# A change to a kernel

A Trainium2 kernel in Tile for eight cores. Each change is traced through the code before it is run; then its result is given, and at the end why.

## The inputs

From the reference program:

~~~python
kernel_name = 'mk_macaron_d1_jaxref_r8_150ebf'
_drawn_inputs = setup_float32
def setup_float32(seed: int=0):
    np.random.seed(seed)
    _w = jnp.asarray
    def _L0_attn_setup():
        import jax, jax.numpy as jnp
        import numpy as np
        B, S, E = (2, 512, 128)
        H = 16
        W = 32
        def _chunk3(x):
            prev = jnp.pad(x[:, :-1], ((0, 0), (1, 0), (0, 0), (0, 0), (0, 0)))
            nxt = jnp.pad(x[:, 1:], ((0, 0), (0, 1), (0, 0), (0, 0), (0, 0)))
            return jnp.stack([prev, x, nxt], axis=-1)
        key = jax.random.key(0)
        ks = jax.random.split(key, 4)
        hs = jax.random.normal(ks[0], (B, S, E), jnp.float32)
        def lin(k):
            kw, kb = jax.random.split(k)
            return (jax.random.normal(kw, (E, E), jnp.float32) * 0.02, jax.random.normal(kb, (E,), jnp.float32) * 0.02)
        Wq, bq = lin(ks[1])
        Wk, bk = lin(ks[2])
        Wv, bv = lin(ks[3])
        return {'hidden_states': hs, 'Wq': Wq, 'bq': bq, 'Wk': Wk, 'bk': bk, 'Wv': Wv, 'bv': bv}
    _L0_attn_in = _L0_attn_setup()
    def _L0_ffn_setup():
        import jax, jax.numpy as jnp
        import numpy as np
        D_MODEL = 128
        N_EXPERTS = 8
        TOP_K = 2
        HIDDEN = 4 * D_MODEL
        key = jax.random.key(0)
        ks = jax.random.split(key, 6)
        B, S = (2, 256)
        x = jax.random.normal(ks[0], (B, S, D_MODEL), dtype=jnp.float32)
        shared_w1 = jax.random.normal(ks[1], (HIDDEN, D_MODEL), dtype=jnp.float32) * 0.02
        shared_w2 = jax.random.normal(ks[2], (D_MODEL, HIDDEN), dtype=jnp.float32) * 0.02
        experts_w1 = jax.random.normal(ks[3], (N_EXPERTS, HIDDEN, D_MODEL), dtype=jnp.float32) * 0.02
        experts_w2 = jax.random.normal(ks[4], (N_EXPERTS, D_MODEL, HIDDEN), dtype=jnp.float32) * 0.02
        gate_w = jax.random.normal(ks[5], (N_EXPERTS, D_MODEL), dtype=jnp.float32) * 0.02
        return {'x': x, 'shared_w1': shared_w1, 'shared_w2': shared_w2, 'experts_w1': experts_w1, 'experts_w2': experts_w2, 'gate_w': gate_w}
    _L0_ffn_in = _L0_ffn_setup()
    _d = {'L0_attn_hidden_states': _L0_attn_in['hidden_states'], 'L0_attn_Wq': _L0_attn_in['Wq'], 'L0_attn_bq': _L0_attn_in['bq'], 'L0_attn_Wk': _L0_attn_in['Wk'], 'L0_attn_bk': _L0_attn_in['bk'], 'L0_attn_Wv': _L0_attn_in['Wv'], 'L0_attn_bv': _L0_attn_in['bv'], 'L0_ffn_shared_w1': _L0_ffn_in['shared_w1'], 'L0_ffn_shared_w2': _L0_ffn_in['shared_w2'], 'L0_ffn_experts_w1': _L0_ffn_in['experts_w1'], 'L0_ffn_experts_w2': _L0_ffn_in['experts_w2'], 'L0_ffn_gate_w': _L0_ffn_in['gate_w']}
    _x0 = _d['L0_attn_hidden_states']
    _d['L0_attn_hidden_states'] = jax.random.normal(jax.random.fold_in(jax.random.key(0), 1), (2, 1024, 128), dtype=_x0.dtype)
    del _x0
    return _d
def setup_float32(seed=0):
    import zlib
    import numpy as np
    out = dict(_drawn_inputs(seed))
    spreads = {}
    factors = {'L0_attn_Wq': 8.0,
     'L0_attn_bq': 26.34,
     'L0_attn_Wk': 8.0,
     'L0_attn_bk': 64.0,
     'L0_attn_bv': 2.703}
    for name, (base, spread) in spreads.items():
        noise = np.random.default_rng([zlib.crc32(name.encode()), seed]).standard_normal(out[name].shape)
        drawn = base * np.exp(spread * noise) if base else spread * noise
        out[name] = jnp.asarray(drawn.astype(out[name].dtype))
    for name, factor in factors.items():
        out[name] = (out[name] * factor).astype(out[name].dtype)
    return out
def setup_inputs():
    return {k: jnp.asarray(v).astype(jnp.bfloat16) for k, v in setup_float32(0).items()}
~~~

## The kernel

This version passes the check below.

~~~python
from itertools import count, cycle
import numpy as np
import ml_dtypes
from concourse import bass, mybir
BF = mybir.dt.bfloat16
F32 = mybir.dt.float32
ALU = mybir.AluOpType
ACTF = mybir.ActivationFunctionType
AX = mybir.AxisListType
ENG = mybir.EngineType
NEG = -1.0e30
EPS = 1e-5
SCALE = float(1.0 / np.sqrt(8.0))
CH = {"A": [(3, 1), (4, 2), (2, 0), (5, 3)], "B": [(0, 0), (1, 1), (6, 2), (7, 3)]}
def input_shard_spec():
    return {"L0_attn_hidden_states": ("core_a", ("core_b", "hbm"), None)}
def _tables():
    bf = ml_dtypes.bfloat16
    c = np.zeros((128, 408), np.float32)
    for q in range(128):
        if q % 32 < 16:
            c[q, 0 + q % 32] = -1.0
        c[q, 16 + q // 32] = 1.0
        for h in range(4):
            c[q, 24 + h * 32 + q % 32] = 1.0
        c[(q // 8) % 4, 152 + q] = 1.0
        c[q // 32, 280 + q] = 1.0
    r = np.zeros((8, 128, 448), np.float32)
    for p in range(8):
        beg, end = p % 4 == 0, p % 4 == 3
        m = np.zeros((2, 32, 96), np.float32)
        for i in range(32):
            if beg:
                m[0, i, : 32 - i] = NEG
            if end:
                m[1, i, 95 - i :] = NEG
        for g in range(4):
            r[p, 32 * g : 32 * g + 32, :96] = m[0]
            r[p, 32 * g : 32 * g + 32, 96:192] = m[1]
        fl = np.ones(192, np.float32)
        if beg:
            fl[:32] = 0
        if end:
            fl[160:] = 0
        r[p, 0, 192:384] = fl - 1.0
        r[p, :, 384:416] = fl[0]
        r[p, :, 416:448] = fl[191]
    return c.astype(bf), r.astype(bf)
def kernel(tc, ins, outs):
    nc = tc.nc
    x = ins["L0_attn_hidden_states"][:, :, :].rearrange("b s d -> (b s) d")
    outr = outs[0][:, :, :].rearrange("b s d -> (b s) d").rearrange("(r q p t) d -> q p r (t d)", r=8, q=4, t=2)
    cnp, rnp = _tables()
    c_dram = nc.inline_tensor(cnp, name="c_tab")
    r_dram = nc.inline_tensor(rnp, name="r_tab")
    V, S, T, G = nc.vector, nc.scalar, nc.tensor, nc.gpsimd
    with (
        tc.sbuf_pool(name="const", bufs=1) as const,
        tc.sbuf_pool(name="work", bufs=3) as work,
        tc.psum_pool(name="ps", bufs=1) as ps,
        tc.manual_schedule(engines={ENG.PE, ENG.Activation, ENG.SP, ENG.DVE, ENG.Pool}),
    ):
        psh, psf, psm = cycle(range(4)), cycle(range(4, 6)), cycle(range(6, 8))
        n_bank = count()
        def bank(name, dt=F32, pool=None, at=None):
            at = next(pool or psm) if at is None else at
            return ps.tile(
                [128, 512] if dt == F32 else [128, 1024], dt, name=name, tag=f"b{next(n_bank)}", offset=2048 * at
            )
        def bank_pair(name, at):
            return ps.tile([128, 2, 512], F32, name=name, tag=f"b{next(n_bank)}", offset=2048 * at)
        def ct(shape, dt, name):
            return const.tile(shape, dt, name=name)
        xt = {k: ct([128, 128], BF, f"x{k}") for k in "BA"}
        epst = ct([128, 1], F32, "epst")
        V.memset(epst[:], EPS)
        nc.sync.dma_start(out=xt["A"][:], in_=x[64:192, :])
        sw = ct([128, 2, 512], BF, "sw")
        nc.scalar.dma_start(out=sw[:, 0, :], in_=ins["L0_ffn_shared_w1"][:, :].rearrange("(p j) d -> p (j d)", j=4))
        nc.scalar.dma_start(out=sw[:, 1, :], in_=ins["L0_ffn_shared_w2"][:, :])
        warm = ct([128, 1], F32, "warm")
        S.activation(warm[:], epst[:], ACTF.Silu)
        G.dma_start(out=xt["B"][:], in_=x.rearrange("(q p) d -> q p d", q=4)[0:4:3, :, :])
        gw = ct([8, 128], BF, "gw")
        G.dma_start(out=gw[:], in_=ins["L0_ffn_gate_w"][:, :])
        one = ct([128, 128], BF, "one")
        V.memset(one[:], 1.0)
        ident = ct([128, 128], BF, "ident")
        G.affine_select(
            ident[:], one[:], pattern=[[-1, 128]], compare_op=ALU.is_equal, fill=0.0, base=0, channel_multiplier=1
        )
        ew1, ew2 = ins["L0_ffn_experts_w1"], ins["L0_ffn_experts_w2"]
        swT = ct([128, 2, 512], BF, "swT")
        w1T = [[swT[:, 0, j * 128 : j * 128 + 128] for j in range(4)]]
        w2T = [[swT[:, 1, j * 128 : j * 128 + 128] for j in range(4)]]
        for a in range(0, 8, 2):
            t1 = ct([128, 1, 1024], BF, f"w1T{a}")
            t2 = ct([128, 4, 256], BF, f"w2T{a}")
            nc.sync.dma_start_transpose(out=t1[:], in_=ew1[a : a + 2, :, :].rearrange("e h d -> (e h) d"))
            nc.sync.dma_start_transpose(out=t2[:], in_=ew2[a : a + 2, :, :].rearrange("e d h -> (e d) h"))
            for i in range(2):
                w1T.append([t1[:, 0, i * 512 + j * 128 : i * 512 + j * 128 + 128] for j in range(4)])
                w2T.append([t2[:, j, i * 128 : i * 128 + 128] for j in range(4)])
        wT = ct([128, 3, 128], BF, "wT")
        wqkv = ct([128, 3, 128], BF, "wqkv")
        zero = ct([128, 512], BF, "zero")
        V.memset(zero[:], 0.0)
        sts = ct([128, 6, 9], F32, "sts")
        V.memset(sts[:, :, 6:8], 0.0)
        V.memset(sts[:, :, 8:9], EPS * 128)
        n_ln = iter(range(6))
        mhalf = ct([128, 1], F32, "mhalf")
        G.memset(mhalf[:], -0.5)
        brow = ct([128, 3, 128], BF, "brow")
        G.memset(brow[:], 0.0)
        def keep_busy(n, w=512):
            pw = bank("pw", pool=psf)
            for _ in range(n):
                T.matmul(pw[:, :w], lhsT=zero[:, :128], rhs=zero[:, :w], start=True, stop=True)
            return pw
        def busy_with(p, n, lo=144):
            for _ in range(n):
                T.matmul(p[:, lo:512], lhsT=zero[:, :128], rhs=zero[:, lo:512], start=True, stop=True)
        keep_busy(5)
        class Ln:
            def __init__(self, xin):
                self.x = xin
                self.st = sts[:, next(n_ln), :]
                self.mv = work.tile([128, 2], F32, name="mv")
                self.rs = work.tile([128, 1], F32, name="rs")
            def stats(self):
                V.bn_stats(self.st[:, 0:6], self.x)
            def aggr(self):
                V.bn_aggr(self.mv[:], self.st)
            def rstd(self):
                G.tensor_tensor(self.rs[:], self.mv[:, 1:2], mhalf[:], ALU.pow)
            def norm(self, eng=None):
                self.xn = work.tile([128, 128], BF, name="xn")
                (eng or V).tensor_scalar(self.xn[:], self.x, self.mv[:, 0:1], self.rs[:, 0:1], ALU.subtract, ALU.mult)
            def flip(self, pool=None):
                pt = bank("pt", BF, pool)
                T.transpose(pt[:, :128], self.xn[:], ident[:])
                return pt[:, :128]
        gwT = ct([128, 8], BF, "gwT")
        def gates(xs, name):
            R = []
            for k, xnT in xs:
                p = bank("plg")
                T.matmul(p[:, :8], lhsT=xnT, rhs=gwT[:], start=True, stop=True)
                l = work.tile([128, 8], F32, name="l")
                V.tensor_copy(l[:], p[:, :8])
                R.append([k, l])
            for r in R:
                v = work.tile([128, 8], F32, name="v")
                V.max(v[:], r[1][:])
                r.append(v)
            d = work.tile([128, 2], F32, name="d")
            for i, r in enumerate(R):
                V.tensor_sub(d[:, i : i + 1], r[2][:, 0:1], r[2][:, 1:2])
            return R, name, d
        def gates_tanh(st):
            th = work.tile([128, 2], F32, name="th")
            S.activation(th[:], st[2][:], ACTF.Tanh, scale=0.5)
            for i, r in enumerate(st[0]):
                r.append(th[:, i : i + 1])
        def gates_end(st):
            R, name, _ = st
            for r in R:
                k, l, v, th = r
                h2 = work.tile([128, 1], F32, name="h2")
                V.tensor_scalar(h2[:], th, -0.25, 0.25, ALU.mult, ALU.add)
                a = work.tile([128, 8], F32, name="a")
                V.tensor_scalar(a[:], l[:], v[:, 0:1], th, ALU.is_ge, ALU.mult)
                r += [h2, a]
            for k, l, v, th, h2, a in R:
                V.tensor_scalar(a[:], a[:], 0.5, h2[:, 0:1], ALU.mult, ALU.add)
            out = {}
            for k, l, v, th, h2, a in R:
                g = ct([128, 8], F32, f"{name}{k}")
                V.scalar_tensor_tensor(g[:], l[:], v[:, 1:2], a[:], ALU.is_ge, ALU.mult)
                out[k] = g
            return out
        class Ffn:
            def __init__(self, lead=2):
                self.q, self.lead, self.sums, self.lazy = [], lead, [], False
            def push(self, e, xnT, acc_in, acc_out, g, last=False, pool=None):
                hp = bank("hp", pool=psh)
                for j in range(4):
                    T.matmul(hp[:, j * 128 : (j + 1) * 128], lhsT=w1T[e][j], rhs=xnT, start=True, stop=True)
                s = work.tile([128, 512], BF, name="s", bufs=6)
                w = 256 if last else 512
                for o in range(0, 512, w):
                    S.activation(s[:, o : o + w], hp[:, o : o + w], ACTF.Silu)
                self.q.append((e, s, acc_in, acc_out, g))
                if len(self.q) > self.lead:
                    self.pop(pool)
            def pop(self, pool=None):
                e, s, acc_in, acc_out, g = self.q.pop(0)
                eo = bank("eo", pool=pool or psf)
                for j in range(4):
                    T.matmul(eo[:, :128], lhsT=s[:, j * 128 : (j + 1) * 128], rhs=w2T[e][j], start=j == 0, stop=j == 3)
                sc = 0.5 if e == 0 else (lambda: g()[:, e - 1 : e])
                self.sums.append((acc_out, eo[:, :128], sc, acc_in))
                if not self.lazy:
                    self.flush()
            def flush(self, n=99):
                for acc_out, eo, sc, acc_in in self.sums[:n]:
                    V.scalar_tensor_tensor(acc_out, eo, sc() if callable(sc) else sc, acc_in, ALU.mult, ALU.add)
                del self.sums[:n]
        xnT = {k: ct([128, 128], BF, f"xnT{k}") for k in "BA"}
        acc1 = {k: ct([128, 128], F32, f"acc1{k}") for k in "BA"}
        lnB, lnA = Ln(xt["B"][:]), Ln(xt["A"][:])
        lnA.stats()
        lnA.aggr()
        lnA.rstd()
        lnB.stats()
        lnB.aggr()
        lnA.norm()
        lnB.rstd()
        def prep_shared(m, copy):
            p = bank("psw", BF, pool=psf)
            for j in range(4):
                src = sw[:, 0, j * 128 : (j + 1) * 128] if m == 0 else sw[:, 1, :].rearrange("p (a j) -> p j a", j=4)[:, j, :]
                T.transpose(p[:, j * 128 : (j + 1) * 128], src, ident[:])
            copy(swT[:, m, :], p[:, :512])
        for i, n in enumerate("qkv"):
            G.dma_start(out=wqkv[:, i, :], in_=ins[f"L0_attn_W{n}"][:, :])
        for i, n in enumerate("qkv"):
            rows = 1 if i else 4
            G.dma_start(
                out=brow[0:rows, i, :],
                in_=ins[f"L0_attn_b{n}"][:].rearrange("(o p) -> o p", o=1).to_broadcast([rows, 128]),
            )
        pid = nc.gpsimd.partition_id()
        cst = ct([128, 408], BF, "cst")
        G.dma_start(out=cst[:], in_=c_dram[:, :])
        sel = cst[:, 0:16]
        bmask = cst[:, 16:20].rearrange("p (a o) -> p a o", o=1)
        hot = cst[:, 24:152]
        hrow = cst[:, 280:408].rearrange("p (o q) -> p o q", o=1).to_broadcast([128, 4, 128])
        rk = ct([128, 448], BF, "rk")
        G.dma_start(out=rk[:], in_=r_dram[bass.ds(pid, 1), :, :].rearrange("a p c -> (a p) c"))
        absent = rk[:, 192:384]
        vaug = {k: ct([96, 4, 16, 9], BF, f"vaug{k}") for k in "AB"}
        mx = {k: ct([128, 1, 16], BF, f"mx{k}") for k in "AB"}
        md = {k: ct([128, 4, 32], BF, f"md{k}") for k in "AB"}
        for k in "AB":
            G.memset(vaug[k][:], 1.0)
            G.memset(md[k][:], 0.0)
        G.tensor_tensor(brow[:, 0, :], brow[:, 0, :], cst[:, 152:280], ALU.mult)
        bcv = ct([128, 129], F32, "bcv")
        bvb = bcv[:, 1:129]
        wqm = ct([128, 544], BF, "wqm")
        G.memset(wqm[:], 0.0)
        f1 = Ffn(4)
        gt = {}
        def f1_push(e, k, pool=None):
            f1.push(e, xnT[k][:], xt[k][:] if e == 0 else acc1[k][:], acc1[k][:], (lambda k=k: gt[k]), pool=pool)
        prep_shared(0, S.copy)
        keep_busy(1)
        V.tensor_copy(xnT["A"][:], lnA.flip())
        p = bank("pg", BF)
        T.transpose(p[:, :8], gw[:], ident[:8, :8])
        V.tensor_copy(gwT[:], p[:, :8])
        lnB.norm()
        keep_busy(1, 256)
        f1_push(0, "A")
        V.tensor_copy(xnT["B"][:], lnB.flip())
        f1_push(1, "A")
        prep_shared(1, V.tensor_copy)
        f1_push(0, "B")
        gst = gates([(q, xnT[q][:]) for q in "AB"], "g1")
        gates_tanh(gst)
        f1_push(2, "A")
        f1.lazy = True
        f1_push(1, "B", psm)
        f1.flush()
        f1_push(3, "A", psm)
        gt = gates_end(gst)
        f1.flush()
        f1.lazy = False
        f1_push(2, "B", psm)
        f1_push(4, "A")
        f1_push(3, "B")
        f1_push(4, "B")
        f1_push(5, "A")
        f1_push(6, "A")
        f1.pop()
        f1.lead = 3
        f1_push(5, "B")
        f1_push(7, "A")
        f1_push(8, "A")
        f1_push(6, "B")
        f1_push(7, "B")
        f1.pop()
        f1.lead = 9
        x2T = ct([128, 256], BF, "x2T")
        x2E = ct([128, 192], BF, "x2E")
        ev = ct([128, 8, 2, 32], BF, "ev")
        kT = ct([128, 256], BF, "kT")
        kE = ct([128, 192], BF, "kE")
        qbd = {k: ct([128, 4, 4, 32], BF, f"qbd{k}") for k in "AB"}
        def project_q(p, rhs, r=slice(0, 4), last=True):
            for h in range(4):
                T.matmul(
                    p[:, :].rearrange("p (j h q) -> p j h q", j=4, h=4)[:, r, h, :],
                    lhsT=wqm[:, h * 128 : h * 128 + 128], rhs=rhs, start=False, stop=last and h == 3,
                )
        def bias_q(name, at, n=4):
            p = bank(name, at=at)
            T.matmul(p[:, : n * 128], lhsT=brow[:, 0, :], rhs=hrow[:, :n], start=True, stop=False)
            return p
        def win(c, t, tE):
            if c == 0:
                return tE[:, 0:96]
            if c == 7:
                return tE[:, 96:192]
            return t[:, 32 * (c - 1) : 32 * (c - 1) + 96]
        def project_v(k, p, part=range(4)):
            for i in part:
                c = CH[k][i][0]
                edge = {0: 0, 7: 1}.get(c)
                o = p[:96, i * 128 : (i + 1) * 128]
                T.matmul(o, lhsT=win(c, x2T, x2E), rhs=wT[:, 2, :], start=k == "A" or i == 0, stop=k == "A")
                if edge is not None:
                    T.matmul(
                        o, lhsT=absent[:, edge * 96 : edge * 96 + 96], rhs=brow[:, 2, :], start=False, stop=i == 3
                    )
            return p
        def copy_v(k, p):
            S.copy(vaug[k][:, :, :, 0:8], p[:96, :].rearrange("p (c h d) -> p c h d", c=4, h=16))
        def q_rows(k, r, j):
            return qbd[k][r, j, :, :].rearrange("p h q -> p (h q)")
        def max_mm(k, g, pa, part=range(4)):
            r = slice(32 * g, 32 * g + 32)
            for i in part:
                c, j = CH[k][i]
                edge = {0: 0, 7: 1}.get(c)
                o = pa[:, i * 96 : (i + 1) * 96]
                if edge is not None:
                    T.matmul(o, lhsT=hot[r, :], rhs=rk[r, edge * 96 : edge * 96 + 96], start=True, stop=False)
                T.matmul(o, lhsT=q_rows(k, r, j), rhs=win(c, kT, kE)[r, :], start=edge is None, stop=True)
        def max_red(k, g, pa, part=range(4)):
            cs = slice(part[0], part[-1] + 1, part[1] - part[0])
            V.tensor_reduce(
                mx[k][:, 0, 4 * g : 4 * g + 8].rearrange("p (a c) -> p a c", a=2)[:, :, cs],
                pa[:, :, :384].rearrange("p a (c k) -> p a c k", c=4)[:, :, cs, :], AX.X, ALU.max,
            )
        def max_red1(k, g, pa):
            V.tensor_reduce(
                mx[k][:, 0, 4 * g : 4 * g + 4], pa[:, :384].rearrange("p (c k) -> p c k", c=4), AX.X, ALU.max
            )
        P = {k: [ct([96, 4, 128], BF, f"P{k}{g}") for g in range(4)] for k in "AB"}
        nm = {k: ct([128, 128], BF, f"nm{k}") for k in "AB"}
        def score_mm(k, g, pb):
            r = slice(32 * g, 32 * g + 32)
            for i, (c, j) in enumerate(CH[k]):
                edge = {0: 0, 7: 1}.get(c)
                o = pb[:96, i * 128 : (i + 1) * 128]
                T.matmul(o, lhsT=win(c, kT, kE)[r, :], rhs=q_rows(k, r, j), start=i == 0, stop=False)
                if edge is not None:
                    T.matmul(o, lhsT=rk[r, edge * 96 : edge * 96 + 96], rhs=hot[r, :], start=False, stop=False)
        def flip_max(k):
            V.tensor_tensor(
                md[k][:, :, 0:16], mx[k][:].to_broadcast([128, 4, 16]), bmask.to_broadcast([128, 4, 16]), ALU.mult
            )
            V.transpose(nm[k][:], md[k][:].rearrange("p a c -> p (a c)"))
        def exp_bank(k, g, pb):
            for i in range(4):
                T.matmul(
                    pb[g][:96, i * 128 : (i + 1) * 128],
                    lhsT=sel[:, 4 * g + i : 4 * g + i + 1].to_broadcast([128, 96]), rhs=nm[k][:],
                    start=False, stop=i == 3,
                )
            S.activation(P[k][g][:].rearrange("p c k -> p (c k)"), pb[g][:96, :], ACTF.Exp, scale=SCALE)
        INNER, OUTER, MID, EDGE = range(2), range(2, 4), range(1, 3), range(0, 4, 3)
        with tc.collective(replica_groups=[list(range(8))], shared_outs=[ev[:]], sems=1) as cc:
            (recv,) = cc.sems
            lnA, lnB = Ln(acc1["A"][:]), Ln(acc1["B"][:])
            lnA.stats()
            f1_push(8, "B")
            f1.pop()
            lnA.aggr()
            lnA.rstd()
            f1.pop()
            pw = bank("pw3", BF)
            for i in range(3):
                T.transpose(pw[:, i * 128 : i * 128 + 128], wqkv[:, i, :], ident[:])
            f1.pop()
            p = bank("pbc")
            T.matmul(p[:, 0:1], lhsT=brow[:, 1, :], rhs=one[:, 0:1], start=True, stop=True)
            T.matmul(p[:, 1:129], lhsT=one[:], rhs=brow[:, 2, :], start=True, stop=True)
            S.activation(warm[:], zero[:, 0:1], ACTF.Exp)
            S.copy(
                wqm[:].rearrange("p (h x) -> p h x", h=4)[:, :, 0:128].rearrange("p h (g y) -> p h g y", g=4)[:, :, :, 0:8],
                pw[:, 0:128].rearrange("p (g h y) -> p h g y", g=4, h=4),
            )
            S.copy(wT[:, 1:3, :].rearrange("p a d -> p (a d)"), pw[:, 128:384])
            S.copy(bcv[:], p[:, 0:129])
            lnA.norm()
            lnB.stats()
            lnB.aggr()
            lnB.rstd()
            keep_busy(4)
            pqA = [bias_q("pqA", 4, 2)]
            V.tensor_copy(x2T[:, 64:192], lnA.flip())
            pqB = bias_q("pqB", 0)
            qf = {k: qbd[k][:].rearrange("p j h q -> p (j h q)") for k in "AB"}
            project_q(pqA[0], x2T[:, 96:160], slice(0, 2))
            S.copy(qf["A"][:, 128:384], pqA[0][:, :256])
            pk = [bank("pk")]
            T.matmul(pk[0][:, 64:192], lhsT=wT[:, 1, :], rhs=x2T[:, 64:192], start=True, stop=True)
            pqA.append(bias_q("pqA", 1, 2))
            lnB.norm()
            V.tensor_scalar_add(kT[:, 64:192], pk[0][:, 64:192], bcv[:, 0:1])
            for j in range(2):
                project_q(pqA[1], x2T[:, 64 + 96 * j : 96 + 96 * j], slice(j, j + 1), j == 1)
            S.copy(x2E[:, 32:160], lnB.flip())
            S.copy(qbd["A"][:, 0:4:3], pqA[1][:, :256].rearrange("p (j h q) -> p j h q", j=2, h=4))
            pa = [bank_pair("pa", 2), bank_pair("pa", 4)]
            for g in range(4):
                max_mm("A", g, pa[g // 2][:, g % 2, :], INNER)
            for u in range(2):
                max_red("A", 2 * u, pa[u], INNER)
            cc.remote_dma_broadcast_einops(
                ev[:], x2E[:, 32:160].rearrange("p (a t) -> p a t", a=4)[:, 0:4:3, :],
                remote_sem=recv, repeat="R p a t -> S p R a t",
            )
            G.tensor_copy(x2T[:, 0:64], x2E[:, 32:96])
            G.tensor_copy(x2T[:, 192:256], x2E[:, 96:160])
            pk.append(bank("pk"))
            T.matmul(pk[1][:, 0:64], lhsT=wT[:, 1, :], rhs=x2E[:, 32:96], start=True, stop=True)
            T.matmul(pk[1][:, 192:256], lhsT=wT[:, 1, :], rhs=x2E[:, 96:160], start=True, stop=True)
            project_q(pqB, x2E[:, 32:160])
            kc, pc = [t.rearrange("p (a t) -> p a t", a=4)[:, 0:4:3, :] for t in (kT[:], pk[1][:, :256])]
            S.activation(kc, pc, ACTF.Identity, bias=bcv[:, 0:1])
            S.copy(qf["B"], pqB[:, :])
            pv = bank("pv")
            for part in INNER, OUTER:
                project_v("A", pv, part)
            copy_v("A", pv)
            cc.wait_inc(recv, 16, acquire=[ev[:]])
        acc2 = {k: ct([128, 128], F32, f"acc2{k}") for k in "BA"}
        def pv_mm(k, po, gs):
            for g in gs:
                for h in range(4 * g, 4 * g + 4):
                    for i, (_, j) in enumerate(CH[k]):
                        T.matmul(
                            po[32 * j : 32 * j + 32, h * 9 : h * 9 + 9],
                            lhsT=P[k][g][:, i, (h % 4) * 32 : (h % 4) * 32 + 32],
                            rhs=vaug[k][:, i, h, :], start=True, stop=True,
                            tile_position=(0, 32 * j),
                        )
        def pv_rec(k, po):
            pov = po[:, :144].rearrange("p (h d) -> p h d", d=9)
            rec = work.tile([128, 16, 1], F32, name="rec")
            V.reciprocal(rec[:], pov[:, :, 8:9])
            return pov, rec
        def pv_mul(pov, rec):
            at = work.tile([128, 16, 8], F32, name="at")
            V.tensor_tensor(at[:], pov[:, :, 0:8], rec[:].to_broadcast([128, 16, 8]), ALU.mult)
            return at
        def pv_add(k, at):
            V.tensor_add(acc2[k][:], at[:].rearrange("p h d -> p (h d)"), acc1[k][:])
        lo, hi = (pid + 7) % 8, (pid + 1) % 8
        G.tensor_tensor(
            x2E[:, 0:32], ev[:, bass.ds(lo, 1), 1, :].rearrange("p a t -> p (a t)"), rk[:, 384:416], ALU.mult
        )
        G.tensor_tensor(
            x2E[:, 160:192], ev[:, bass.ds(hi, 1), 0, :].rearrange("p a t -> p (a t)"), rk[:, 416:448], ALU.mult
        )
        G.tensor_copy(kE[:, 32:96], kT[:, 0:64])
        G.tensor_copy(kE[:, 96:160], kT[:, 192:256])
        for k in "AB":
            G.tensor_tensor(acc1[k][:], acc1[k][:], bvb, ALU.add)
        for g in range(4):
            max_mm("A", g, pa[g // 2][:, g % 2, :], OUTER)
        max_red("A", 0, pa[0], OUTER)
        p = bank("pke")
        edges = [t.rearrange("p (a t) -> p a t", t=32)[:, 0:6:5, :] for t in (x2E[:], absent, kE[:])]
        T.matmul(p[:, :64], lhsT=wT[:, 1, :], rhs=edges[0], start=True, stop=False)
        T.matmul(p[:, :64], lhsT=brow[:, 1, :], rhs=edges[1], start=False, stop=True)
        S.activation(edges[2], p[:, :64].rearrange("p (a t) -> p a t", a=2), ACTF.Identity, bias=bcv[:, 0:1])
        pb = [bank("pb", at=g) for g in range(4)]
        for g in range(4):
            score_mm("A", g, pb[g])
        max_red("A", 2, pa[1], OUTER)
        flip_max("A")
        paB = bank_pair("pa", 4)
        for g in range(2):
            max_mm("B", g, paB[:, g, :], MID)
        pa = [bank("pa") for g in range(2)]
        for g in range(4):
            if g < 2:
                max_mm("B", g, paB[:, g, :], EDGE)
            else:
                max_mm("B", g, pa[g - 2])
        for g in range(4):
            exp_bank("A", g, pb)
        max_red("B", 0, paB, MID)
        max_red("B", 0, paB, EDGE)
        for g in range(2):
            max_red1("B", 2 + g, pa[g])
        pv = bank("pv", at=4)
        project_v("B", pv)
        pb = [bank("pb"), *(bank("pb", at=i) for i in (5, 0, 1))]
        for g in range(4):
            score_mm("B", g, pb[g])
        poA = bank("po")
        pv_mm("A", poA, (0, 1, 2))
        flip_max("B")
        pv_mm("A", poA, (3,))
        copy_v("B", pv)
        exp_bank("B", 0, pb)
        lnA, lnB = Ln(acc2["A"][:]), Ln(acc2["B"][:])
        pov, rec = pv_rec("A", poA)
        for g in range(1, 4):
            exp_bank("B", g, pb)
        at = pv_mul(pov, rec)
        pv_add("A", at)
        lnA.stats()
        lnA.aggr()
        lnA.rstd()
        x3T = {k: ct([128, 128], BF, f"x3T{k}") for k in "BA"}
        poB = bank("po")
        busy_with(poB, 3)
        pv_mm("B", poB, (0, 1, 2))
        lnA.norm()
        ptA = lnA.flip()
        pv_mm("B", poB, (3,))
        V.tensor_copy(x3T["A"][:], ptA)
        pov, rec = pv_rec("B", poB)
        at = pv_mul(pov, rec)
        pv_add("B", at)
        acc3 = {k: ct([128, 128], F32, f"acc3{k}") for k in "BA"}
        mine = {k: ct([128, 128], BF, f"mine{k}") for k in "BA"}
        f2 = Ffn(3)
        g2 = {}
        def push2(k, e, pool=None):
            f2.push(
                e, x3T[k][:], acc2[k][:] if e == 0 else acc3[k][:],
                mine[k][:] if e == 8 else acc3[k][:], (lambda k=k: g2[k][k]), last=(k, e) == ("B", 8), pool=pool,
            )
        def gather(k):
            every = [ct([32, 8, 2, 128], BF, f"every{k}{h}") for h in range(2)]
            with tc.collective(replica_groups=[list(range(8))], shared_outs=[t[:] for t in every], sems=2) as cc:
                for h in range(2):
                    cc.remote_dma_broadcast_einops(
                        every[h][:],
                        mine[k][64 * h : 64 * h + 64, :].rearrange_multi_partition("(p t) f -> p t f", t=2),
                        remote_sem=cc.sems[h], repeat="R p t f -> S p R t f",
                    )
                for h in range(2):
                    cc.wait_inc(cc.sems[h], 16, acquire=[every[h][:]])
            for h in range(2):
                (nc.scalar if k == "B" and h else nc.sync).dma_start(
                    out=outr[1 + h if k == "A" else 3 * h, :, :, :], in_=every[h][:].rearrange("p r t f -> p r (t f)")
                )
        def gate_head(k):
            p = bank("plg")
            T.matmul(p[:, :8], lhsT=x3T[k][:], rhs=gwT[:], start=True, stop=True)
            l, v, d, th = [work.tile([128, n], F32, name=f"{c}{k}") for c, n in (("l", 8), ("v", 8), ("d", 1), ("th", 1))]
            V.tensor_copy(l[:], p[:, :8])
            return l, v, d, th
        def gate_tail(k, l, v, th):
            h2 = work.tile([128, 1], F32, name="h2")
            a = work.tile([128, 8], F32, name="a")
            g2[k] = {k: ct([128, 8], F32, f"g2{k}")}
            yield V.tensor_scalar(h2[:], th[:], -0.25, 0.25, ALU.mult, ALU.add)
            yield V.tensor_scalar(a[:], l[:], v[:, 0:1], th[:, 0:1], ALU.is_ge, ALU.mult)
            yield V.tensor_scalar(a[:], a[:], 0.5, h2[:, 0:1], ALU.mult, ALU.add)
            yield V.scalar_tensor_tensor(g2[k][k][:], l[:], v[:, 1:2], a[:], ALU.is_ge, ALU.mult)
        f2.lazy = True
        push2("A", 0)
        l, v, d, th = gate_head("A")
        lnB.stats()
        V.max(v[:], l[:])
        push2("A", 1)
        lnB.aggr()
        V.tensor_sub(d[:], v[:, 0:1], v[:, 1:2])
        lnB.rstd()
        S.activation(th[:], d[:], ACTF.Tanh, scale=0.5)
        push2("A", 2)
        push2("A", 3, psm)
        gen = gate_tail("A", l, v, th)
        next(gen)
        next(gen)
        f2.flush()
        next(gen)
        lnB.norm()
        next(gen)
        push2("A", 4, psm)
        f2.flush()
        push2("A", 5)
        push2("A", 6)
        ptB = lnB.flip()
        V.tensor_copy(x3T["B"][:], ptB)
        f2.flush()
        push2("A", 7)
        l, v, d, th = gate_head("B")
        f2.flush()
        V.max(v[:], l[:])
        push2("A", 8)
        f2.flush()
        V.tensor_sub(d[:], v[:, 0:1], v[:, 1:2])
        S.activation(th[:], d[:], ACTF.Tanh, scale=0.5)
        push2("B", 0)
        f2.flush()
        gen = gate_tail("B", l, v, th)
        next(gen)
        next(gen)
        push2("B", 1)
        f2.flush()
        next(gen)
        push2("B", 2)
        f2.flush()
        next(gen)
        f2.lazy = False
        for e in range(3, 9):
            push2("B", e)
            if e == 3:
                gather("A")
            if e == 4:
                f2.pop()
                f2.lead = 2
        for _ in range(2):
            f2.pop()
        gather("B")
~~~

## The check

Each version is built for the chip and then run in the instruction-level simulator with its race detector on. The run must end, and the outputs must be finite and agree with the reference within bounds. A version can fail by a data race, a semaphore race, a deadlock, NaN or inf, wrong values, a read of memory that it has not written, or a refusal by the build. The simulator fills memory that was never written with NaN and refuses most reads of bytes that still belong to an earlier tile. Tile gives a tile its slot at its first write; tiles of one tag take their slots in the order in which the code first writes them, while other ready work may be reordered; a deadlock over slots is found when the kernel is built.

## Change 1, to the kernel above

~~~diff
--- before.py
+++ after.py
@@ -1,4 +1,4 @@
-from itertools import count, cycle
+from itertools import count
 import numpy as np
 import ml_dtypes
 from concourse import bass, mybir
@@ -57,18 +57,19 @@
     with (
         tc.sbuf_pool(name="const", bufs=1) as const,
         tc.sbuf_pool(name="work", bufs=3) as work,
-        tc.psum_pool(name="ps", bufs=1) as ps,
+        tc.psum_pool(name="psf", bufs=6) as psf,
+        tc.psum_pool(name="psm", bufs=2) as psm,
         tc.manual_schedule(engines={ENG.PE, ENG.Activation, ENG.SP, ENG.DVE, ENG.Pool}),
     ):
-        psh, psf, psm = cycle(range(4)), cycle(range(4, 6)), cycle(range(6, 8))
         n_bank = count()
         def bank(name, dt=F32, pool=None, at=None):
-            at = next(pool or psm) if at is None else at
-            return ps.tile(
-                [128, 512] if dt == F32 else [128, 1024], dt, name=name, tag=f"b{next(n_bank)}", offset=2048 * at
-            )
+            shape = [128, 512] if dt == F32 else [128, 1024]
+            if at is not None:
+                return psf.tile(shape, dt, name=name, tag=f"b{next(n_bank)}", bufs=1, offset=2048 * at)
+            pool = pool or psm
+            return pool.tile(shape, dt, name=name, tag="ps" + pool.name)
         def bank_pair(name, at):
-            return ps.tile([128, 2, 512], F32, name=name, tag=f"b{next(n_bank)}", offset=2048 * at)
+            return psf.tile([128, 2, 512], F32, name=name, tag=f"b{next(n_bank)}", bufs=1, offset=2048 * at)
         def ct(shape, dt, name):
             return const.tile(shape, dt, name=name)
         xt = {k: ct([128, 128], BF, f"x{k}") for k in "BA"}
@@ -184,7 +185,7 @@
             def __init__(self, lead=2):
                 self.q, self.lead, self.sums, self.lazy = [], lead, [], False
             def push(self, e, xnT, acc_in, acc_out, g, last=False, pool=None):
-                hp = bank("hp", pool=psh)
+                hp = bank("hp", pool=psf)
                 for j in range(4):
                     T.matmul(hp[:, j * 128 : (j + 1) * 128], lhsT=w1T[e][j], rhs=xnT, start=True, stop=True)
                 s = work.tile([128, 512], BF, name="s", bufs=6)
~~~

### Trace

1. Hunks in order.
   - The import loses `cycle`.
   - The single PSUM pool `ps` becomes `psf` (bufs=6) and `psm` (bufs=2). The three iterators `psh`, `psf`, `psm` go, and two of the names are reused for pools.
   - `bank()` with `at` makes a one-buffer tile in `psf` at `2048 * at`. Without `at` it makes a tile under the rotating tag `"ps" + pool.name`.
   - `bank_pair()` moves to `psf` with the same offsets.
   - `Ffn.push` takes `hp` from `psf` instead of banks 0 to 3, so `hp`, `eo`, `pw` and `psw` share one tag.

2. Names. `cycle` appeared only on the removed iterator line, and `psh` only there and in `push`. The uses `pool=psf`, `pool or psf`, `f1_push(1, "B", psm)`, `push2("A", 3, psm)` and `pool or psm` now pass pool objects, which is what `pool.tile(...)` needs. `flip(self, pool=None)` passes None and gets `psm`. No stale name remains. `pool.name` is an attribute of the builder's pool; the pools are made with `name="psf"` and `name="psm"`, and the printed lines show nothing further.

3. Space. F32 `[128, 512]` is 2048 bytes per partition and BF `[128, 1024]` is also 2048, so one tag has uniform slots of one bank. `psf` has 6 x 2048 = 12288 bytes and `psm` 2 x 2048 = 4096, together 16384. The Trainium skill (PSUM) gives 8 banks of 2 KiB, so this is exactly full.
   The fixed tiles must therefore overlay the six slots. Their `at` values are 4, 0, 1, pairs at 2 and 4, then 0 to 3, a pair at 4, then 4, then 5, 0, 1. The highest byte is 2048 x 6 = 12288, inside `psf`, so none reaches into `psm`. Overlaid one-buffer tags with an explicit offset occur already in the old `ps`; whether the builder also overlays them on an offset-free tag is not printed. If it did not, at least 12 banks would be wanted and the build would refuse. That stays as a risk.

4. Do rotating and fixed tiles of `psf` live at the same time? The last rotating tile before attention is `pw` of `keep_busy(4)`, just before `pqA = [bias_q("pqA", 4, 2)]`. Between there and `push2("A", 0)`, every `bank()` without `at` (`pt`, `pk`, `pv` of A, `pke`, the two `pa`, `pb[0]`, `po`) passes no pool and goes to `psm`. `busy_with` allocates nothing. The uses are thus two phases with the fixed tiles between. Before the first phase change, all f1 `eo` tiles have their `V.scalar_tensor_tensor` traced: `f1.lazy = False` since the third push group, and the three late `f1.pop()` calls each flush. After the second, the fixed tiles' last readers are `exp_bank("B", g, pb)` and `copy_v("B", pv)`, both before `f2`. Nothing is held across a boundary by a later reader.

5. Rotating tag `pspsf`, first trips, if the slots are taken in turn: `pw` slot 0, `psw` 1, `pw` 2, `pw` 3, `hp`(0,A) 4, `hp`(1,A) 5, `psw` 0, `hp`(0,B) 1, `hp`(2,A) 2, `hp`(1,B) 3, `hp`(3,A) 4. The reuse of 0 follows matmuls on the same engine with no reader. Slot 1 at `hp`(0,B) waits for the `S.copy` of `prep_shared(0, S.copy)`, issued before the Silu of (0,A). Slot 4 at `hp`(3,A) waits for Silu(0,A), traced far earlier. No wait points forward.

6. Could lazy sums hold `eo` too long and close a loop over slots? In f1, the push of (1,B) pops (0,A) into `psm` and flushes next; the push of (3,A) pops (1,A) into `psm`, and `gates_end` then `f1.flush()` follow without another `psm` tile. Pending is one at a time. Pushes after that flush in place.

7. In f2 with lead 3: A0, A1, A2 pop nothing; A3 pops A0 into `psm`, flushed before the push of A4; A4 pops A1 into `psm`, flushed at once. A5 pops A2 and A6 pops A3 into `psf`, giving the order `hp`5, `eo`2, `hp`6, `eo`3, and `f2.flush()` comes before `hp`7. At most two `eo` are pending, with six slots. The flush needs `g2["A"]`, whose last write is the final `next(gen)` before A4. Its operands do not depend on a later `psf` tile. No cycle here.

8. Middle and last trips. At `push2("B", 3)` onward each push adds `hp` and one `eo`, flushed immediately. The tile six back is an `hp` or `eo` of three pushes earlier, whose Silu or sum was traced earlier. The last pushes end with pops only: three `eo` in a row after B8, the pop inside the push included, each read at once by VectorE. This phase closes.

9. `psm` with two slots. The order of creation is the same as under `cycle(range(6, 8))`, so the question is whether first-write order differs from creation order within the tag. The pair `pa` for B: `max_mm("B", g, pa[g - 2])` writes them in order 0, 1. `pb[0]` is written by `score_mm("B", 0, ...)` before `poA`, matching creation. `pb[0]` waits for `max_red1("B", 2, ...)`, `poA` for `max_red1("B", 3, ...)`; both are traced before. If the slots are taken in turn, `poB` waits for Exp of B's group 0, `ptA` waits for `pv_mul` on `poA`. That multiply precedes `lnA.norm()` on VectorE. No wait is on a later instruction.

10. Accumulation flags with `hp` and `eo` now in mixed banks. The skill's PSUM page says a start matmul clears bits over the whole bank and quadrants, so a second group's start on the same bank and quadrants would spoil a group still open there. Each rotating tile owns a whole bank until release. `eo` accumulates with `start=j == 0` in its own bank; `hp` uses complete single-matmul groups per 128 columns. Old bits are cleared by the first start. `pqB` stays open from `bias_q` to `project_q`, and only `psm` and fixed tiles at 4, 1, 2 to 3, 4 to 5 are touched meanwhile. No sum is cut.

11. Bank conflict. A TensorE write to a reused bank beside an ACT or DVE read would be an error by the same page. Reuse goes through tile release, which depends on all accessors, for a tag slot. For a fixed tile over a slot, such as `pqA` at 4 over an old `hp` or `eo`, the ordering rests on address overlap between tags, the mechanism by which the removed `b{n}` tags of `ps` shared banks. Semaphores and collectives are untouched: `cc.sems`, `wait_inc` and the DMAs have no changed line.

12. Weighing. Values, shapes and reader order do not change; only bank choice does. The riskiest new access is a fixed `psf` tile over the six-slot tag; the offsets end at 12288 bytes and step 4's phase separation closes its lifetime side. The remaining doubt is a build refusal over placing both kinds in one pool, which is possible but not shown by any line. Forecast: the version passes.

Verdict before the run: it passes the check (chance of passing: 82 in 100).

### Result

The version was refused by the build.

~~~text
ValueError: Not enough space for pool "psf" with 24 kb per partition, max_allocated=0 in MemoryType.PSUM. There was 8 banks left
Pool allocated at kernel.py:73
~~~

## Trying a fix

Step 3 found this. The 24 kb of `psf` match its twelve banks: six rotating `pspsf` slots, 12 kb, plus the offset tiles' 12 kb span, against 8 banks left. Placing rotating `psf` tiles by offset too supplies the overlay, keeping six shared banks and `psm`.

~~~diff
--- before.py
+++ after.py
@@ -62,7 +62,9 @@
         tc.manual_schedule(engines={ENG.PE, ENG.Activation, ENG.SP, ENG.DVE, ENG.Pool}),
     ):
-        n_bank = count()
+        n_bank, n_psf = count(), count()
         def bank(name, dt=F32, pool=None, at=None):
             shape = [128, 512] if dt == F32 else [128, 1024]
+            if at is None and pool is psf:
+                at = next(n_psf) % 6
             if at is not None:
                 return psf.tile(shape, dt, name=name, tag=f"b{next(n_bank)}", bufs=1, offset=2048 * at)
~~~

Every `psf` tile now carries an offset below 12288 bytes, so `psf` takes 12 kb and `psm` 4 kb, filling eight banks exactly. Overlapping first writes stay in program order; every earlier `hp`, `eo` or fixed tile has its last reader traced before its bytes return, lazy sums included. What remains is the untested `psm` tag of two slots and its mixed element types, a small risk, since its order equals the old cycle. Chance of passing: 90 in 100.

The patched version passed the check.

The run confirms that `psf` fits once every one of its tiles carries an offset; it was not run on a chip. The patch cures the fault for the check. It gives up part of the change: `psf` rotates through a counter over explicit banks, as the old cycles did, so its `bufs=6` no longer sets the rotation. The six banks shared by `hp`, `eo`, `pw` and `psw`, and the two-slot tag of `psm`, stay.

## Why change 1 failed

The rule, inferred from the message's total and borne out by the passing run: a tag without an offset gets space of its own and is not laid over tags that have one. The Trainium skill's PSUM page sets the limit, 8 banks of 2 KiB per partition. Before the change every tile of `ps` stated its address, with `at` at most 7, so all its tags shared those banks.

On a chip. The build refuses this version, so no program exists and nothing reaches a chip.

The trace in hindsight. Step 3 went wrong. It reached the right place and the right figure, then left it as a risk and let the forecast rest on overlay. Its second paragraph opens "The fixed tiles must therefore overlay the six slots", which derives the layout from the need to fit. Its "exactly full" counts only the rotating slots of `psf`; with the fixed span `psf` asks for 24 kb, and `psm` needs 4 kb more, against 16 kb.

Its support, that overlaid tags with an offset "occur already in the old `ps`", covers only tiles that all state an address. The removed lines of `bank()` and `bank_pair()` put `offset=2048 * at` on every one; the new rotating line has none, while both fixed lines still do. That difference was printed, and it is where the old precedent stops applying.

Step 11 repeats the error by calling address overlap "the mechanism by which the removed `b{n}` tags of `ps` shared banks" for a tag that has no stated address. Step 12's "offsets end at 12288 bytes" counts only the fixed half.

The recounts of slots and pops in steps 5 to 8 hold but for one detail. They concern a layout this version never gets, though the patched version rotates over six banks in the same order. Step 8 puts the tile six back at "three pushes earlier"; from the extra `f2.pop()` at `e == 4` on it is for some `eo` tiles only two pushes back, such as the `hp` of B3 for the `eo` popped by the push of B5. Its Silu or sum is still traced earlier, so the step's conclusion stands.

To carry over. When a change mixes tags with an explicit `offset` and tags without one in a single pool, add the two extents together unless a line places the second over the first, add what the other PSUM pools open at the same time need, and compare the total with the 8 PSUM banks.
